# A change to a kernel

A Trainium2 kernel in Tile for eight cores. Each change is traced through the code before it is run; then its result is given, and at the end why.

## The inputs

From the reference program:

~~~python
kernel_name = 'mk_sandwich_d2_jaxref_r8_517e64'
~~~

The reference program's inputs, by name, type and shape, before any split over the cores:

~~~text
L0_attn_x: bfloat16 [4, 1024, 128]
L0_attn_Wq: bfloat16 [128, 128]
L0_attn_bq: bfloat16 [128]
L0_attn_Wk: bfloat16 [128, 128]
L0_attn_bk: bfloat16 [128]
L0_attn_Wv: bfloat16 [128, 128]
L0_attn_bv: bfloat16 [128]
L0_attn_Wo: bfloat16 [128, 128]
L0_attn_bo: bfloat16 [128]
L0_ffn_Wg: bfloat16 [16, 128]
L0_ffn_W1: bfloat16 [16, 128, 128]
L0_ffn_W2: bfloat16 [16, 64, 128]
L0_ffn_Ws1: bfloat16 [128, 256]
L0_ffn_Ws2: bfloat16 [128, 128]
L1_attn_norm_w: bfloat16 [128]
L1_attn_skip_w: bfloat16 [256, 128]
L1_attn_in_w: bfloat16 [256, 128]
L1_attn_conv_w: bfloat16 [256, 1, 4]
L1_attn_conv_b: bfloat16 [256]
L1_attn_Wd1: bfloat16 [64, 256]
L1_attn_Wd2_w: bfloat16 [256, 64]
L1_attn_Wd2_b: bfloat16 [256]
L1_attn_WB: bfloat16 [16, 256]
L1_attn_WC: bfloat16 [16, 256]
L1_attn_A_log: bfloat16 [256, 16]
L1_attn_W_D: bfloat16 [256]
L1_attn_out_w: bfloat16 [128, 256]
L1_ffn_gate_w: bfloat16 [8, 128]
L1_ffn_w1: bfloat16 [8, 341, 128]
L1_ffn_w2: bfloat16 [8, 341, 128]
L1_ffn_w3: bfloat16 [8, 128, 341]
~~~

## The kernel

This version passes the check below. Parts that the changes do not touch are left out, as marked.

~~~python
import numpy as np
from concourse import mybir
import concourse.bass as bass
from concourse.libnrt import PhysicalAddress, get_dma_mask_from_physical, logical_to_physical_core_id
dt = mybir.dt
AF = mybir.ActivationFunctionType
OP = mybir.AluOpType
F32, F16, BF, I32 = dt.float32, dt.float16, dt.bfloat16, dt.int32
EPS = 1e-5
HID = 341
HT = (114, 114, 113)
WOWN = 2 * 342 + 384
def input_shard_spec():
    chip = ("core_a", "core_b", "hbm")
    return {
        "L0_attn_x": (("core_a", "core_b"), "hbm", None),
        "L1_attn_skip_w": ("hbm", None),
        "L1_attn_Wd2_w": ("hbm", None),
        "L1_attn_Wd2_b": ("hbm",),
        "L1_attn_A_log": ("hbm", None),
        "L1_attn_W_D": ("hbm",),
        "L1_attn_out_w": (None, "hbm"),
# ... lines 23 to 26 left out
def _constants():
# ... lines 28 to 40 left out
    ]
    cat = lambda xs: np.concatenate([np.asarray(x, dtype=np.float16) for x in xs], axis=1)
    return cat(early), cat(late)
def _phys(arm, r):
    return logical_to_physical_core_id(arm.logical - arm.logical % 8 + r, arm.node_id_4, trn_type="TRN2")
def _engines(mask):
    return [e for e in range(16) if mask >> e & 1]
def _bits(es):
    return sum(1 << e for e in es)
def kernel(tc, ins, outs):
    nc = tc.nc
    V, S, G, T, SY = nc.vector, nc.scalar, nc.gpsimd, nc.tensor, nc.sync
    POOL = mybir.EngineType.Pool
# ... lines 54 to 61 left out
    oth0 = (1 - half) * 128
    def bc(ap, shape):
        return ap.to_broadcast(shape)
    import contextlib
    with contextlib.ExitStack() as es:
        ET = mybir.EngineType
        es.enter_context(tc.manual_schedule(engines={ET.PE, ET.Activation, ET.DVE, ET.Pool}))
        W = es.enter_context(tc.sbuf_pool(name="w", bufs=1))
        st = es.enter_context(tc.sbuf_pool(name="st", bufs=2))
        def wt(shape, d, name):
            return W.tile(shape, d, name=name)
        EXPLN = "natural_log_exp_and_others"
        zero = wt([128, 640], BF, "zero")
        V.memset(zero[:].bitcast(F32), 0.0)
        epsc = wt([128, 3], F32, "epsc")
        V.memset(epsc[:, 0:1], EPS)
        V.memset(epsc[:, 1:2], EPS * EPS)
        V.memset(epsc[:, 2:3], EPS / 4096.0 ** 2)
        ones = wt([1, 128], BF, "ones")
        V.memset(ones[:], 1.0)
        x0 = wt([128, 4, 128], BF, "x0")
        tv = lambda ap: ap.rearrange("p (q t) -> p t q", t=4)
        seq_ = lambda ap: ap.rearrange("p (q t) -> p q t", t=4)
        tmaj = lambda ap: ap.rearrange("p (t q) -> p q t", t=4)
        SY.dma_start(out=x0[:], in_=ins["L0_attn_x"][0].rearrange("(p t) f -> p t f", t=4))
        ke = wt([128, 416], F16, "ke")
        S.dma_start(out=ke[:], in_=early_d[:, :])
# ... lines 89 to 148 left out
        wown = wt([128, WOWN], BF, "wown")
        wall = wt([128, 8, WOWN], BF, "wall")
        s_mine = wt([128, 128], F16, "s_mine")
        s_peer = wt([128, 128], F16, "s_peer")
# ... lines 153 to 156 left out
        ysum = wt([128, 512], F32, "ysum")
        fin = wt([128, 4, 128], BF, "fin")
        gath = wt([128, 2, 8, 256], BF, "gath")
        vexp = wt([128, 4, 4, 4, 32], F16, "vexp")
# ... lines 161 to 169 left out
        cc = es.enter_context(tc.collective(
            replica_groups=[list(range(8))],
            shared_outs=[wall[:], s_peer[:], xfull[:], ysum[:], gath[:]],
            sems=6))
        sem_w, sem_s, sem_x, sem_y, *sem_g = cc.sems
        def pair_send(sem, jobs, both):
            for arm in tc.SwitchCoreId([POOL], n=256):
# ... lines 177 to 181 left out
                for r in ranks:
# ... lines 183 to 187 left out
                    d, s_ = jobs(me, r)
                    tr.append(bass.RemoteDMATransfer(
                        dma_engine_mask=_bits(free), srcs=[s_],
                        dsts=[bass.Dst(d, rid=pa.rid, pnc=pa.pnc, write_sem=sem.sem)],
                        alu_op=bass.HOSTGEN_ALU_COPY))
                cc.remote_dma_fused(tr)
        GRP = ((0, 1), (2, 3))
        shift = wt([128, 4], F32, "shift")
        def stats(src, ts):
            b6 = st.tile([128, 2, 6], F32, name="b6", bufs=4)
            mv = st.tile([128, 2, 2], F32, name="mv", bufs=6)
            for k, t in enumerate(ts):
                V.bn_stats(b6[:, k, :], src(t))
            for k in range(2):
                V.bn_aggr(mv[:, k, :], b6[:, k, :])
            return mv
        def rstd(mv, scale=1.0, col=0):
            lv = st.tile([128, 2], F32, name="lv", bufs=4)
            rr = st.tile([128, 2], F32, name="rr", bufs=8)
            S.activation(lv[:], mv[:, :, 1], AF.Ln, bias=epsc[:, col : col + 1], scale=scale)
            S.activation(rr[:], lv[:], AF.Exp, scale=-0.5)
            return rr
        def neg_mr(e, mv, r):
            o = st.tile([128, 2], F32, name="nm", bufs=8)
            if e is V:
                V.scalar_tensor_tensor(o[:], mv[:, :, 0], -1.0, r[:], OP.mult, OP.mult)
            else:
                G.tensor_tensor(o[:], mv[:, :, 0], r[:], OP.mult)
                G.tensor_scalar(o[:], o[:], -1.0, None, OP.mult)
            return o
        def post(src, x_prev, name, acc, eps_col=0, **kw):
            first = []
            for ts in GRP:
                mv = stats(src, ts)
                first.append((mv, rstd(mv, col=eps_col)))
            xn = W.tile([128, 4, 128], F32, name=name)
            res = []
            for (mv, r), ts in zip(first, GRP):
                for k, t in enumerate(ts):
                    V.scalar_tensor_tensor(xn[:, t, :], src(t), r[:, k : k + 1], x_prev[:, t, :], OP.mult, OP.add)
                mv2 = stats(lambda t: xn[:, t, :], ts)
                res.append((mv2, rstd(mv2, **kw)))
            for (mv, r), ts in zip(first, GRP):
                nm = neg_mr(G, mv, r)
                sl = shift[:, ts[0] : ts[0] + 2]
                if acc == 0:
                    G.tensor_copy(sl, nm[:])
                else:
                    G.tensor_tensor(sl, sl, nm[:], OP.add)
            return xn, res
        def normed(x, res, out_, engines):
            for (mv, r), ts in zip(res, GRP):
                nm = neg_mr(V, mv, r)
                for k, t in enumerate(ts):
                    e = engines[t]
                    if e is S:
                        S.activation(out_[:, t, :], x[:, t, :], AF.Identity, bias=nm[:, k : k + 1], scale=r[:, k : k + 1])
                    else:
                        e.tensor_scalar(out_[:, t, :], x[:, t, :], r[:, k : k + 1], nm[:, k : k + 1], OP.mult, OP.add)
        with tc.psum_pool(name="p1", bufs=1) as P1, tc.sbuf_pool(name="wk1", bufs=2) as wk:
            def trp(d=F16):
                return P1.tile([128, 1024] if d != F32 else [128, 512], d, name="tr", tag="tr", bufs=2)
            def mmp(shape):
                return P1.tile(shape, F32, name="mm", tag="mm", bufs=6)
            def warm(n):
                z = mmp([128, 512])
                for _ in range(n):
                    T.matmul(z[:], lhsT=zero[:, 0:128], rhs=zero[:, 128:640], start=True, stop=True)
            warm(8)
            res = []
            for ts in GRP:
                mv = stats(lambda t: x0[:, t, :], ts)
                res.append((mv, rstd(mv)))
            G.tensor_copy(bqkf[:], bqk[:])
            hmaskf = wt([128, 4], F32, "hmaskf")
            G.tensor_copy(hmaskf[:], hmask)
            xh = wk.tile([128, 4, 128], F16, name="xh")
            normed(x0, res, xh, (V, S, V, V))
            G.tensor_copy(ident32[:], ident)
            wT = wt([128, 4, 128], BF, "wT")
            p = trp(BF)
            for i in (1, 0, 2, 3):
                T.transpose(p[:, i * 128 : (i + 1) * 128], wqkvo[:, i, :], identb[:])
# ... lines 271 to 276 left out
            xT = wk.tile([128, 512], F16, name="xT")
# ... lines 278 to 282 left out
            for c in range(4):
                T.matmul(zv[:, c, :], lhsT=xT[:, c * 128 : (c + 1) * 128], rhs=wT[:, 2, :], start=c == 0, stop=False, skip_group_check=True)
                T.matmul(zv[:, c, :], lhsT=ones[:], rhs=bvo[:, 0, :], start=False, stop=c == 3, skip_group_check=True)
            def feat(i, z):
                ee = wk.tile([128, 512], F32, name="fe")
                rr = wk.tile([128, 512], F32, name="fr")
                S.activation(ee[:], z[:], AF.Exp, bias=bqk[:, i : i + 1])
                if i:
                    V.tensor_scalar(rr[:], z[:], bqkf[:, i : i + 1], 0.0, OP.add, OP.max)
                else:
                    S.activation(rr[:], z[:], AF.Relu, bias=bqk[:, i : i + 1])
                o = wk.tile([128, 512], F16, name="qk%d" % i)
                V.scalar_tensor_tensor(o[:], ee[:], 1.0, rr[:], OP.min, OP.add)
                return o
            kT = feat(1, zk)
            warm(4)
# ... lines 299 to 302 left out
            vt = wk.tile([128, 4, 128], F16, name="vt")
            S.activation(vt[:], zv[:], AF.Copy, scale=1.0 / 16)
            S.activation(wT[:, 3, :], pw[:, 384:512], AF.Copy, scale=16.0)
            qx = wk.tile([128, 4, 512], F16, name="qx")
# ... lines 307 to 311 left out
            kt = wk.tile([128, 4, 128], F16, name="kt")
# ... lines 313 to 316 left out
            ssb = wk.tile([128, 3, 128], F16, name="ssb")
            oT = mmp([128, 512])
            cm4 = bc(cmask.unsqueeze(1), [128, 4, 128])
            KIND = "DPAAPAADPAAPDPAD"
            def scores(n):
                c, g = divmod(n, 4)
                sc = mmp([128, 4, 128])
                T.matmul(sc[:], lhsT=kT[32 * g : 32 * g + 32, c * 128 : (c + 1) * 128],
                         rhs=qx[32 * g : 32 * g + 32, :, c * 128 : (c + 1) * 128], start=True, stop=True)
                sm = wk.tile([128, 4, 128], F16, name="sm", bufs=8)
                if KIND[n] == "D":
                    V.tensor_tensor(sm[:], sc[:], cm4, OP.mult)
                else:
                    sf = wk.tile([128, 4, 128], F16, name="sf", bufs=6)
                    S.activation(sf[:], sc[:], AF.Copy)
                    (G if KIND[n] == "P" else V).tensor_tensor(sm[:], sf[:], cm4, OP.mult)
                return sm
            def values(n, sm):
                c, g = divmod(n, 4)
                for hh in range(4):
                    T.matmul(oT[32 * g : 32 * g + 32, c * 128 : (c + 1) * 128], lhsT=vexp[:, c, g, hh, :],
                             rhs=sm[:, hh, :], start=(c == 0 and hh == 0), stop=False, skip_group_check=True)
            sms = []
            for n in range(4):
                sms.append(scores(n))
            spx = mmp([128, 4, 128])
            for c in (3, 0, 1, 2):
                for cc_ in range(c + 1):
                    T.matmul(spx[:, c, :], lhsT=kt[:, cc_, :], rhs=vt[:, cc_, :], start=(c == 3 and cc_ == 0), stop=cc_ == c, skip_group_check=True)
            wps = trp(F32)
            for n in range(4, 22, 2):
                if n < 16:
                    sms.append(scores(n))
                    sms.append(scores(n + 1))
                else:
                    for _ in range(2):
                        T.matmul(wps[:], lhsT=zero[:, 0:128], rhs=zero[:, 128:640], start=True, stop=True)
                if n == 4:
                    V.tensor_tensor(s_mine[:], spx[:, 3, :], bmask, OP.mult)
                    pair_send(sem_s, lambda me, r: (s_peer[:], s_mine[:]), False)
                if n == 8:
                    V.tensor_tensor(ssb[:], spx[:, 0:3, :], bc(bmask.unsqueeze(1), [128, 3, 128]), OP.mult)
                if n == 18:
                    for c in range(1, 4):
                        T.matmul(oT[:, c * 128 : (c + 1) * 128], lhsT=ssb[:, c - 1, :], rhs=qT[:, c * 128 : (c + 1) * 128],
                                 start=False, stop=False, skip_group_check=True)
                if n >= 6:
                    values(n - 6, sms[n - 6])
                    values(n - 5, sms[n - 5])
            cc.wait_inc(sem_s, 16, acquire=[s_peer[:]])
            spre = wk.tile([128, 128], F16, name="spre")
            V.tensor_scalar(spre[:], s_peer[:], flag[:, 0:1], None, OP.mult)
            T.matmul(oT[:], lhsT=spre[:], rhs=qT[:], start=False, stop=True, skip_group_check=True)
            oTs = wk.tile([128, 512], F16, name="oTs")
            S.activation(oTs[:], oT[:], AF.Copy)
            ao = mmp([128, 4, 128])
            for t in range(4):
                T.matmul(ao[:, t, :], lhsT=ones[:], rhs=bvo[:, 1, :], start=t == 0, stop=False, skip_group_check=True)
            for t in range(4):
                T.matmul(ao[:, t, :], lhsT=tv(oTs[:])[:, t, :], rhs=wT[:, 3, :], start=False, stop=t == 3, skip_group_check=True)
            p = trp(BF)
            T.transpose(p[:, 0:16], wg[:], identb[0:16, 0:16])
# ... lines 379 to 383 left out
            for k in range(2):
                p = P1.tile([128, 1024], BF, name="mm", tag="mm", bufs=6)
                for i in range(3):
                    T.transpose(p[:, i * 114 : i * 114 + HT[i]], wn[0 : HT[i], k, i, :], identb[0 : HT[i], 0 : HT[i]])
                wp.append(p)
            p3 = P1.tile([128, 1024], BF, name="mm", tag="mm", bufs=6)
            for i in range(3):
# ... lines 391 to 394 left out
            G.memset(cT8[:].bitcast(F32), 0.0)
            x1, res = post(lambda t: ao[:, t, :], x0, "x1", 0)
            S.preload_act_table_set("silu_and_others")
            xh = wk.tile([128, 4, 128], F32, name="xh32")
            normed(x1, res, xh, (V, G, V, G))
            def hilo(pp, xT, xlo):
                for g in range(2):
                    ps = pp[g][:, 0:256].rearrange("p (t q) -> p t q", t=2)
                    if g:
                        S.activation(tv(xT[:])[:, 2:4, :], ps, AF.Copy)
                    else:
                        V.tensor_copy(tv(xT[:])[:, 0:2, :], ps)
                    V.tensor_tensor(tv(xlo[:])[:, 2 * g : 2 * g + 2, :], ps, tv(xT[:])[:, 2 * g : 2 * g + 2, :], OP.subtract)
            def logits(lg, xT, xlo, w):
                for t in range(4):
                    T.matmul(lg[:, t, :], lhsT=tv(xT[:])[:, t, :], rhs=w, start=t == 0, stop=False, skip_group_check=True)
                    T.matmul(lg[:, t, :], lhsT=tv(xlo[:])[:, t, :], rhs=w, start=False, stop=t == 3, skip_group_check=True)
            pp = [trp(F32), trp(F32)]
            for t in range(4):
                T.transpose(pp[t // 2][:, t % 2 * 128 : t % 2 * 128 + 128], xh[:, t, :], ident32[:])
            xT = wk.tile([128, 512], F16, name="xT")
            xlo = wk.tile([128, 512], F16, name="xlo")
# ... lines 417 to 419 left out
            csb = wk.tile([128, 4, 512], F16, name="csb", bufs=1)
            def front(j):
                gp, up = mmp([128, 512]), mmp([128, 512])
                if j == 8:
                    lhs = (ws1[:, 128:256], ws1[:, 0:128])
                else:
                    lhs = [w1[:, u, 2 * j : 2 * j + 2, :].rearrange("p a b -> p (a b)") for u in (1, 0)]
                T.matmul(gp[:], lhsT=lhs[0], rhs=xT[:], start=True, stop=True)
                T.matmul(up[:], lhsT=lhs[1], rhs=xT[:], start=True, stop=True)
                sg = wk.tile([128, 512], F16, name="sg", bufs=4)
                S.activation(sg[:], gp[:], AF.Silu)
                h0[j] = wk.tile([128, 512], F16, name="h0", bufs=5)
                return lambda: V.tensor_tensor(h0[j][:], up[:], sg[:], OP.mult)
            def weigh(j):
                hts[j] = wk.tile([128, 512], F16, name="hT", bufs=6)
                if j >= 4:
                    (G if j == 5 else V).tensor_tensor(hts[j][:], h0[j][:], csb[:, j - 4, :], OP.mult)
                    return
                cb_ = mmp([128, 512])
                T.matmul(cb_[:], lhsT=sel16[:, j * 128 : (j + 1) * 128], rhs=cT16[:], start=True, stop=True)
                if j % 2:
                    cs = wk.tile([128, 512], F16, name="cs", bufs=3)
# ... lines 442 to 445 left out
            def down(j):
                hT = h0[8] if j == 8 else hts[j]
                rw = ws2[:] if j == 8 else w2[:, j, :]
                for t in range(4):
                    T.matmul(mo[:, t, :], lhsT=tv(hT[:])[:, t, :], rhs=rw, start=(j == 8 and t == 0),
                             stop=(j == 7 and t == 3), skip_group_check=True)
            m8 = st.tile([128, 4, 8], F32, name="m8")
            d, th, k_, em, e_ = (st.tile([128, 4, 16], F32, name=n) for n in ("rd", "rth", "rk", "rem", "re"))
            den = st.tile([128, 4], F32, name="rden")
            cwt = st.tile([128, 4, 16], F16, name="rcw")
# ... lines 456 to 514 left out
            for i in range(2):
                p = trp()
                for k in range(4):
                    T.transpose(p[:, k * 128 : (k + 1) * 128], inwk[:, i, k, :], ident)
                pin.append(p)
            warm(8)
            S.activation(inT[:, 0].rearrange("p a b -> p (a b)"), pin[0][:, 0:512], AF.Copy)
            nwf = wt([128, 1], F32, "nwf")
            G.tensor_copy(nwf[:], wcol[:, 2:3])
            x2, res = post(lambda t: mo[:, t, :], x1, "x2", 1, scale=1.0 + EPS, col=1)
            p = P1.tile([128, 1024], BF, name="mm", tag="mm", bufs=6)
            T.transpose(p[:, 0:128], skw[:], identb[:])
# ... lines 527 to 534 left out
            xh = wk.tile([128, 4, 128], F16, name="xh")
            normed(x2, res, xh, (V, S, V, G))
            pq = [P1.tile([128, 1024], F16, name="mm", tag="mm", bufs=6) for _ in range(2)]
# ... lines 538 to 541 left out
            S.activation(inT[:, 1].rearrange("p a b -> p (a b)"), pin[1][:, 0:512], AF.Copy)
            pair_send(sem_x, lambda me, r: (xfull[:, 32 + 512 * (me % 2) : 32 + 512 * (me % 2) + 512], xm[:]), True)
            wd2T = wt([64, 128], BF, "wd2T")
            S.activation(wd2T[:], pm[0:64, 384:512], AF.Copy)
            pd = mmp([128, 2, 128])
            for i in range(2):
                T.matmul(pd[:, i, :], lhsT=wd1[:, i, :], rhs=wd2T[:], start=i == 0, stop=i == 1, skip_group_check=True)
            warm(8)
            wrep = wt([128, 2, 2, 8, 16], BF, "wrep")
# ... lines 551 to 554 left out
            S.activation(ael[:], pm[:, 320:336], AF.Exp)
            r3 = [(mv, rstd(mv)) for mv, _ in res]
            wdT = wt([128, 2, 128], F16, "wdT")
            V.tensor_copy(wdT[:], pd[:])
# ... lines 559 to 565 left out
            for (mv, r_), ts in zip(r3, GRP):
                r = st.tile([128, 2], F32, name="r4096", bufs=2)
                G.tensor_scalar(r[:], r_[:], 1.0 / 4096, None, OP.mult)
                nm = neg_mr(G, mv, r)
                for k, t in enumerate(ts):
                    G.tensor_scalar(xh3[:, t, :], x2[:, t, :], r[:, k : k + 1], nm[:, k : k + 1], OP.mult, OP.add)
            wdf = wt([128, 1], F32, "wdf")
            G.tensor_scalar(wdf[:], wcol[:, 1:2], 1.0 / 4096, None, OP.mult)
            wdiag = wt([128, 128], BF, "wdiag")
            G.tensor_scalar(wdiag[:], ident, wdf[:, 0:1], None, OP.mult)
            unflag = wt([128, 1], F32, "unflag")
            G.tensor_scalar(unflag[:], flag[:], -1.0, 1.0, OP.mult, OP.add)
            cc.wait_inc(sem_w, inc, acquire=[wall[:]])
        with tc.psum_pool(name="p2", bufs=1, reuse_waits="tile") as P2, tc.sbuf_pool(name="wk2", bufs=2, reuse_waits="tile") as wk:
            def db():
                return P2.tile([128, 1024], F32, name="db", tag="db", bufs=2)
            def xb_():
                return P2.tile([128, 1024], F32, name="xb", tag="xb", bufs=1)
            def mm2(o, lhs, src, first=True, last=True):
                for h in range(2):
                    T.matmul(o[:, h * 512 : (h + 1) * 512], lhsT=lhs, rhs=src(h), start=first, stop=last, skip_group_check=True)
            def warm(n):
                z = db()
                for _ in range(n):
                    T.matmul(z[:, 0:512], lhsT=zero[:, 0:128], rhs=zero[:, 128:640], start=True, stop=True)
            hs = lambda h: slice(h * 512, (h + 1) * 512)
            xs = wt([128, 2, 1024], F16, "xs")
            oo = [db(), db()]
            for h in range(2):
                for i in range(2):
                    for k in range(4):
                        T.matmul(oo[i][:, hs(h)], lhsT=inT[:, i, k, :], rhs=xfull[:, 29 + k + h * 512 : 29 + k + h * 512 + 512],
                                 start=k == 0, stop=k == 3, skip_group_check=True)
                    S.activation(xs[:, i, hs(h)], oo[i][:, hs(h)], AF.Silu, bias=cb[:, i : i + 1])
            S.preload_act_table_set("softplus")
            xsh = lambda i: (lambda h: xs[:, i, hs(h)])
            delta = wt([128, 1024], F16, "delta")
            dx = wt([128, 1024], F16, "dx")
            o = xb_()
            for h in range(2):
                for i in range(2):
                    T.matmul(o[:, hs(h)], lhsT=wdT[:, i, :], rhs=xs[:, i, hs(h)], start=i == 0, stop=i == 1, skip_group_check=True)
            rep = [wt([128, 1024], F16, "rep%d" % b) for b in range(2)]
            ro = []
            for b in range(2):
                q = P2.tile([128, 1024], F32, name="yps", tag="yps", bufs=1) if b else db()
                for i in range(2):
                    mm2(q, wrep[:, i, b].rearrange("p a b -> p (a b)"), xsh(i), i == 0, i == 1)
                ro.append(q)
            for h in range(2):
                S.activation(delta[:, hs(h)], o[:, hs(h)], AF.Softplus, bias=wcol[:, 0:1])
            S.preload_act_table_set("exp_and_others")
            V.tensor_scalar(rep[0][:], ro[0][:], 1.0 / 64, None, OP.mult)
# ... lines 619 to 622 left out
            def dpsum(j):
                dps[j] = db()
                if j < 4:
                    for _ in range(2):
                        T.matmul(dps[j][:, 0:512], lhsT=zero[:, 0:128], rhs=zero[:, 128:640], start=True, stop=True, skip_group_check=True)
                mm2(dps[j], sel_all[:, j * 128 : (j + 1) * 128], lambda h: delta[:, hs(h)])
            def decay(j):
                ab[j] = wk.tile([128, 1024], F32, name="ab", bufs=6)
                S.activation(ab[j][:], dps[j][:], AF.Exp, scale=aneg[:, j : j + 1])
            def xspread(j):
                xb[j] = wk.tile([128, 1024], F16, name="xbs", bufs=10)
                SY.dma_start(out=xb[j][:], in_=dx[8 * j : 8 * j + 8, :].unsqueeze(1).to_broadcast([8, 16, 1024]))
            for j in range(1, 11):
                xspread(j)
            def inject(e, j):
                bb[j] = wk.tile([128, 1024], F16, name="bb", bufs=5)
                e.tensor_tensor(bb[j][:], xb[j][:], rep[0][:], OP.mult)
            def project(e, j):
                pr[j] = wk.tile([128, 1024], F16, name="pr", bufs=6)
                e.tensor_tensor(pr[j][:], hh[j][:], rep[1][:], OP.mult)
            def reduce(j):
                mm2(yps, rbig[:, 120 - 8 * j : 248 - 8 * j], lambda h: pr[j][:, hs(h)], False, False)
            o, q = db(), xb_()
            ab[0] = wk.tile([128, 1024], F32, name="ab", bufs=6)
            bb[0] = wk.tile([128, 1024], F16, name="bb", bufs=5)
            hh[0] = wk.tile([128, 1024], F16, name="hh", bufs=5)
            for h in range(2):
                T.matmul(o[:, hs(h)], lhsT=sel_all[:, 0:128], rhs=delta[:, hs(h)], start=True, stop=True, skip_group_check=True)
                T.matmul(q[:, hs(h)], lhsT=sel_all[:, 0:128], rhs=dx[:, hs(h)], start=True, stop=True, skip_group_check=True)
                S.activation(ab[0][:, hs(h)], o[:, hs(h)], AF.Exp, scale=aneg[:, 0:1])
                V.tensor_tensor(bb[0][:, hs(h)], q[:, hs(h)], rep[0][:, hs(h)], OP.mult)
                V.tensor_tensor_scan(hh[0][:, hs(h)], ab[0][:, hs(h)], bb[0][:, hs(h)], hh[0][:, 511:512] if h else 0.0, OP.mult, OP.add)
            inject(G, 1)
            dpsum(1)
            decay(1)
            S.activation(rep[1][:], ro[1][:], AF.Copy, scale=1.0 / 64)
            yps = P2.tile([128, 1024], F32, name="yps", tag="yps", bufs=1)
# ... lines 660 to 664 left out
            hh[1] = wk.tile([128, 1024], F16, name="hh", bufs=5)
            V.tensor_tensor_scan(hh[1][:], ab[1][:], bb[1][:], 0.0, OP.mult, OP.add)
            for j in range(16):
                if j + 5 < 16:
# ... lines 669 to 672 left out
                if j > 1:
                    hh[j] = wk.tile([128, 1024], F16, name="hh", bufs=5)
                    if j < 15:
                        V.tensor_tensor_scan(hh[j][:], ab[j][:], bb[j][:], 0.0, OP.mult, OP.add)
                    else:
                        for h in range(2):
                            V.tensor_tensor_scan(hh[j][:, hs(h)], ab[j][:, hs(h)], bb[j][:, hs(h)], hh[j][:, 511:512] if h else 0.0, OP.mult, OP.add)
                            if h == 0:
                                pr[14] = wk.tile([128, 1024], F16, name="pr", bufs=6)
                                V.tensor_tensor(pr[14][:, 512:1024], hh[14][:, 512:1024], rep[1][:, 512:1024], OP.mult)
                        G.tensor_tensor(pr[14][:, 0:512], hh[14][:, 0:512], rep[1][:, 0:512], OP.mult)
                if 2 <= j < 14 and j % 2 == 0:
                    inject(V, j + 2)
                if j in (4, 8, 12):
                    project(V, j - 1)
                if 2 <= j <= 10 and j % 2 == 0:
                    inject(G, j + 5)
                if j % 4 != 3 and j != 14:
                    project(G, j)
                if j == 0:
                    inject(G, 5)
                if j == 13:
                    o = db()
                    mm2(o, skT[:], lambda h: xfull[:, 32 + h * 512 : 32 + (h + 1) * 512])
                    gate = wt([128, 1024], F16, "gate")
                    S.preload_act_table_set("silu_and_others")
                    S.activation(gate[:], o[:], AF.Silu)
                    S.preload_act_table_set(EXPLN)
                if j == 3:
                    mm2(yps, wdiag[:], lambda h: xs[:, 0, hs(h)], True, False)
                if j >= 4:
                    reduce(j - 4)
                if j == 15:
                    reduce(12)
                    reduce(13)
                if j >= 13:
                    warm(3 if j < 15 else 1)
            reduce(14)
            pr15 = wk.tile([128, 1024], F16, name="pr", bufs=6)
            yg2 = wk.tile([128, 1024], F16, name="yg2")
            for h in range(2):
                V.tensor_tensor(pr15[:, hs(h)], hh[15][:, hs(h)], rep[1][:, hs(h)], OP.mult)
                T.matmul(yps[:, hs(h)], lhsT=rbig[:, 0:128], rhs=pr15[:, hs(h)], start=False, stop=True, skip_group_check=True)
            for h in range(2):
                V.tensor_tensor(yg2[:, hs(h)], yps[:, hs(h)], gate[:, hs(h)], OP.mult)
                o = P2.tile([128, 4, 128], F32, name="db", tag="db", bufs=2)
                for t in range(4):
                    T.matmul(o[:, t, :], lhsT=tv(yg2[:, hs(h)])[:, t, :], rhs=outT[:], start=t == 0, stop=t == 3, skip_group_check=True)
                S.activation(ypart[:, 4 * h : 4 * h + 4 - h, :], o[:, 0 : 4 - h, :], AF.Copy)
                if h:
                    V.tensor_copy(ypart[:, 7, :], o[:, 3, :])
            yflat = ypart[:].rearrange("p a b -> p (a b)")
            pair_send(sem_y, lambda me, r: (ysum[:], yflat[:, 512 * (r % 2) : 512 * (r % 2) + 512]), False)
            V.scalar_tensor_tensor(zq_[:], ypart[:, 0:4, :], unflag[:, 0:1], xh3[:], OP.mult, OP.add)
            V.scalar_tensor_tensor(zq_[:], ypart[:, 4:8, :], flag[:, 0:1], zq_[:], OP.mult, OP.add)
            cc.wait_inc(sem_y, 16, acquire=[ysum[:]])
        with tc.psum_pool(name="p3", bufs=1, reuse_waits="tile") as P3, tc.sbuf_pool(name="wk3", bufs=2, reuse_waits="tile") as wk:
            def mm3(shape, d=F32):
                return P3.tile(shape, d, name="m3", tag="m3", bufs=7)
            def warm(n):
                z = mm3([128, 512])
                for _ in range(n):
                    T.matmul(z[:], lhsT=zero[:, 0:128], rhs=zero[:, 128:640], start=True, stop=True)
            warm(30)
            zz = wt([128, 4, 128], F32, "zz")
            ys = ysum[:].rearrange("p (t f) -> p t f", t=4)
            for sl in (slice(0, 2), slice(2, 4)):
                V.tensor_tensor(zz[:, sl, :], zq_[:, sl, :], ys[:, sl, :], OP.add)
            x3, res = post(lambda t: zz[:, t, :], x2, "x3", 2, 2)
            S.preload_act_table_set("silu_and_others")
            x4 = wt([128, 4, 128], F32, "x4")
            normed(x3, res, x4, (V, G, V, G))
            pp = [mm3([128, 512]), mm3([128, 512])]
            for t in range(4):
                T.transpose(pp[t // 2][:, t % 2 * 128 : t % 2 * 128 + 128], x4[:, t, :], ident32[:])
            xT = wk.tile([128, 512], F16, name="xT")
            xlo = wk.tile([128, 512], F16, name="xlo")
            warm(3)
            hilo(pp, xT, xlo)
            fo = P3.tile([128, 4, 128], F32, name="fo", tag="fo", bufs=1)
            items = [divmod(n, 3) + (None,) for n in range(18)]
            for u in range(2):
                items += [divmod(n, 3) + (u,) for n in range(18, 24)]
            NI = len(items)
            def wide(n):
                return 512 if items[n][2] is None else 256
            def toks(ap, u):
                return ap[:] if u is None else tv(ap[:])[:, 2 * u : 2 * u + 2, :]
            def proj(n, col, src):
                e, i, u = items[n]
                h = mm3([128, 512])
                o = h[0 : HT[i], 0 : wide(n)]
                if u is not None:
                    o = o.rearrange("p (t q) -> p t q", t=2)
                T.matmul(o, lhsT=wall[:, e, col + i * 114 : col + i * 114 + HT[i]], rhs=toks(src, u), start=True, stop=True)
                return h
            def gatep(n):
                return proj(n, 0, xT)
            xrs = {}
            rsb = wt([128, 6, 512], F16, "rsb")
            def route(e):
                if e > 1:
                    xr = wk.tile([128, 512], F16, name="xr", bufs=3)
                    (G if e % 2 else V).tensor_tensor(xr[:], rsb[:, e - 2, :], xT[:], OP.mult)
                    xrs[e] = xr
                    return
                rb = mm3([128, 512])
                T.matmul(rb[:], lhsT=sel8[:, e * 128 : (e + 1) * 128], rhs=cT8[:], start=True, stop=True)
                xr = wk.tile([128, 512], F16, name="xr", bufs=3)
                S.activation(xr[:], rb[:], AF.Copy)
                xrs[e] = xr
            def upp(n):
                e = items[n][0]
                return proj(n, 342, xrs[e] if e > 1 else xT)
            def fdown(n, ac):
                e, i, u = items[n]
                m = HT[i]
                for k in range(4 if u is None else 2):
                    t = k if u is None else 2 * u + k
                    lhs = tv(ac[0:m, :])[:, t, :] if u is None else ac[0:m, k * 128 : (k + 1) * 128]
                    T.matmul(fo[:, t, :], lhsT=lhs, rhs=wall[0:m, e, 684 + i * 128 : 684 + (i + 1) * 128],
                             start=(n == 0 and t == 0), stop=(n == NI - 1 and t == 3), skip_group_check=True)
            sgs = {}
            def silu(n):
                m, w = HT[items[n][1]], wide(n)
                sgs[n] = wk.tile([128, 512], F16, name="sg", bufs=4)
                S.activation(sgs[n][0:m, 0:w], h1s.pop(n)[0:m, 0:w], AF.Silu)
            h1s, h2s = {0: gatep(0)}, {}
            lg = mm3([128, 4, 8])
            h2s[0] = upp(0)
            logits(lg, xT, xlo, gwT)
            silu(0)
            for n in (1, 2):
                h1s[n] = gatep(n)
                h2s[n] = upp(n)
            m8 = st.tile([128, 4, 8], F32, name="m8")
            for t in range(4):
                V.max(m8[:, t, :], lg[:, t, :])
            d_ = st.tile([128, 4], F32, name="d_")
            th = st.tile([128, 4], F32, name="th")
            w2_ = st.tile([128, 4], F32, name="w2_")
            k1_ = st.tile([128, 4, 8], F32, name="k1_")
            k2_ = st.tile([128, 4, 8], F32, name="k2_")
            cwt = st.tile([128, 4, 8], F16, name="rcw8")
            V.tensor_tensor(d_[:], m8[:, :, 0], m8[:, :, 1], OP.subtract)
            V.tensor_tensor(k1_[:], lg[:], bc(m8[:, :, 0:1], [128, 4, 8]), OP.is_ge)
            V.tensor_tensor(k2_[:], lg[:], bc(m8[:, :, 1:2], [128, 4, 8]), OP.is_ge)
            S.activation(th[:], d_[:], AF.Tanh, scale=0.5)
            silu(1)
            V.tensor_scalar(w2_[:], th[:], -0.5, 0.5, OP.mult, OP.add)
            V.tensor_tensor(k1_[:], k1_[:], bc(th[:].unsqueeze(2), [128, 4, 8]), OP.mult)
            V.tensor_tensor(k2_[:], k2_[:], bc(w2_[:].unsqueeze(2), [128, 4, 8]), OP.mult)
            V.tensor_tensor(cwt[:], k1_[:], k2_[:], OP.add)
            p = mm3([128, 1024], F16)
            for t in range(4):
                T.transpose(p[0:8, t * 128 : (t + 1) * 128], cwt[:, t, :], ident)
            S.activation(seq_(cT8[0:8, :]), tmaj(p[0:8, 0:512]), AF.Copy)
            silu(2)
            for q in range(6):
                SY.dma_start(out=rsb[:, q, :], in_=cT8[q + 2 : q + 3, :].unsqueeze(1).to_broadcast([1, 128, 512]))
            h1s[3] = gatep(3)
            LAG = 4
            acs = {}
            for n in range(NI + LAG):
                if n < NI:
                    e, i, u = items[n]
                    m, w = HT[i], wide(n)
                    if n not in sgs:
                        silu(n)
                    h2 = h2s.pop(n) if n in h2s else upp(n)
                    ac = wk.tile([128, 512], F16, name="hT", bufs=LAG + 2)
                    V.tensor_tensor(ac[0:m, 0:w], h2[0:m, 0:w], sgs.pop(n)[0:m, 0:w], OP.mult)
                    if n < 2:
                        route(n)
                    if e < 2:
                        a2 = wk.tile([128, 512], F16, name="hT2", bufs=LAG + 2)
                        (V if e else G).tensor_tensor(a2[0:m, :], ac[0:m, :], xrs[e][0:m, :], OP.mult)
                        ac = a2
                    acs[n] = ac
                    if n and n + 3 < NI:
                        h1s[n + 3] = gatep(n + 3)
                    if i == 0 and e and e + 1 not in xrs and e < 7:
                        route(e + 1)
                if n >= LAG:
                    fdown(n - LAG, acs.pop(n - LAG))
            S.preload_act_table_set(EXPLN)
            yv = wt([128, 4, 128], F32, "yv")
            incs = []
            last = []
            for ts in GRP:
                mv = stats(lambda t: fo[:, t, :], ts)
                last.append((mv, rstd(mv)))
            for u, ((mv, r), ts) in enumerate(zip(last, GRP)):
                nm = neg_mr(V, mv, r)
                for k, t in enumerate(ts):
                    V.scalar_tensor_tensor(yv[:, t, :], fo[:, t, :], r[:, k : k + 1], x3[:, t, :], OP.mult, OP.add)
                nm2 = st.tile([128, 2], F32, name="nm2")
                V.tensor_tensor(nm2[:], nm[:], shift[:, ts[0] : ts[0] + 2], OP.add)
                for k, t in enumerate(ts):
                    if k:
                        S.activation(fin[:, t, :], yv[:, t, :], AF.Identity, bias=nm2[:, k : k + 1])
                    else:
                        V.tensor_scalar(fin[:, t, :], yv[:, t, :], nm2[:, k : k + 1], None, OP.add)
                incs.append(cc.remote_dma_broadcast_einops(
                    gath[:, u], fin[:, 2 * u : 2 * u + 2, :].rearrange("p a b -> p (a b)"), remote_sem=sem_g[u], repeat="R p f -> S p R f"))
            orow = outs[0].rearrange("b n f -> (b n) f").rearrange("(r p u v) f -> p u r (v f)", r=8, p=128, u=2)
            for u in range(2):
                cc.wait_inc(sem_g[u], incs[u], acquire=[gath[:, u]])
                for k in range(2):
                    (S if k else SY).dma_start(out=orow[:, u, 4 * k : 4 * k + 4, :], in_=gath[:, u, 4 * k : 4 * k + 4, :])
~~~

## The check

Each version is built for the chip and then run in the instruction-level simulator with its race detector on. The run must end, and the outputs must be finite and agree with the reference within bounds. A version can fail by a data race, a semaphore race, a deadlock, NaN or inf, wrong values, a read of memory that it has not written, or a refusal by the build. The simulator fills memory that was never written with NaN and refuses most reads of bytes that still belong to an earlier tile. Tile gives a tile its slot at its first write; tiles of one tag take their slots in the order in which the code first writes them, while other ready work may be reordered; a deadlock over slots is found when the kernel is built. The race detector takes semaphore waits and drains, with what follows from them, as order. Queue order serves between TensorE's matmuls and transposes, except in the row-tile case below; on another engine it does not order a compute instruction's write after an earlier compute instruction's read, whatever the distance. It also counts as data races, when nothing orders them, two engines on one PSUM bank and 32-partition quadrant, reads included; two matmuls from different row tiles of one tiling mode into one bank and quadrant; and two Pool instructions in which different Q7 cores both read or both write the same 16 partitions, the cores being counted from each operand's start partition. A wait on an engine's compute instruction covers its earlier compute instructions. Most reads of SBUF or PSUM bytes last written under another tensor's name are refused, padding included.

## Change 1, to the kernel above

~~~diff
--- before.py
+++ after.py
@@ -237,13 +237,13 @@
             return xn, res
         def normed(x, res, out_, engines):
             for (mv, r), ts in zip(res, GRP):
-                nm = neg_mr(V, mv, r)
+                nm = neg_mr(V, mv, r) if S in [engines[t] for t in ts] else None
                 for k, t in enumerate(ts):
                     e = engines[t]
                     if e is S:
                         S.activation(out_[:, t, :], x[:, t, :], AF.Identity, bias=nm[:, k : k + 1], scale=r[:, k : k + 1])
                     else:
-                        e.tensor_scalar(out_[:, t, :], x[:, t, :], r[:, k : k + 1], nm[:, k : k + 1], OP.mult, OP.add)
+                        e.tensor_scalar(out_[:, t, :], x[:, t, :], mv[:, k, 0:1], r[:, k : k + 1], OP.subtract, OP.mult)
         with tc.psum_pool(name="p1", bufs=1) as P1, tc.sbuf_pool(name="wk1", bufs=2) as wk:
             def trp(d=F16):
                 return P1.tile([128, 1024] if d != F32 else [128, 512], d, name="tr", tag="tr", bufs=2)
@@ -728,7 +728,7 @@
             cc.wait_inc(sem_y, 16, acquire=[ysum[:]])
         with tc.psum_pool(name="p3", bufs=1, reuse_waits="tile") as P3, tc.sbuf_pool(name="wk3", bufs=2, reuse_waits="tile") as wk:
             def mm3(shape, d=F32):
-                return P3.tile(shape, d, name="m3", tag="m3", bufs=7)
+                return P3.tile(shape, d, name="m3", tag="m3", bufs=6)
             def warm(n):
                 z = mm3([128, 512])
                 for _ in range(n):
@@ -749,10 +749,10 @@
             xlo = wk.tile([128, 512], F16, name="xlo")
             warm(3)
             hilo(pp, xT, xlo)
-            fo = P3.tile([128, 4, 128], F32, name="fo", tag="fo", bufs=1)
-            items = [divmod(n, 3) + (None,) for n in range(18)]
+            fo = [P3.tile([128, 2, 128], F32, name="fo", tag="fo", bufs=2) for _ in range(2)]
+            items = [divmod(n, 3) + (None,) for n in range(12)]
             for u in range(2):
-                items += [divmod(n, 3) + (u,) for n in range(18, 24)]
+                items += [divmod(n, 3) + (u,) for n in range(12, 24)]
             NI = len(items)
             def wide(n):
                 return 512 if items[n][2] is None else 256
@@ -790,8 +790,8 @@
                 for k in range(4 if u is None else 2):
                     t = k if u is None else 2 * u + k
                     lhs = tv(ac[0:m, :])[:, t, :] if u is None else ac[0:m, k * 128 : (k + 1) * 128]
-                    T.matmul(fo[:, t, :], lhsT=lhs, rhs=wall[0:m, e, 684 + i * 128 : 684 + (i + 1) * 128],
-                             start=(n == 0 and t == 0), stop=(n == NI - 1 and t == 3), skip_group_check=True)
+                    T.matmul(fo[t // 2][:, t % 2, :], lhsT=lhs, rhs=wall[0:m, e, 684 + i * 128 : 684 + (i + 1) * 128],
+                             start=(n == 0 and t % 2 == 0), stop=(e == 7 and i == 2 and t % 2 == 1), skip_group_check=True)
             sgs = {}
             def silu(n):
                 m, w = HT[items[n][1]], wide(n)
@@ -830,6 +830,20 @@
             silu(2)
             for q in range(6):
                 SY.dma_start(out=rsb[:, q, :], in_=cT8[q + 2 : q + 3, :].unsqueeze(1).to_broadcast([1, 128, 512]))
+            x3s = wt([128, 4, 128], F32, "x3s")
+            cen = wt([128, 4, 128], F32, "cen")
+            def newton(mv):
+                y, t_, u_, nm = (st.tile([128, 2], F32, name="nw%d" % i, bufs=1) for i in range(4))
+                G.tensor_scalar(nm[:], mv[:, :, 0], -1.0, None, OP.mult)
+                G.tensor_scalar(u_[:], mv[:, :, 1], EPS, None, OP.add)
+                G.tensor_scalar(y[:].bitcast(I32), u_[:].bitcast(I32), -0.5, 1597463007.0, OP.mult, OP.add)
+                G.tensor_scalar(u_[:], u_[:], -0.5, None, OP.mult)
+                for _ in range(3):
+                    G.tensor_tensor(t_[:], y[:], y[:], OP.mult)
+                    G.tensor_tensor(t_[:], t_[:], u_[:], OP.mult)
+                    G.tensor_scalar(t_[:], t_[:], 1.5, None, OP.add)
+                    G.tensor_tensor(y[:], y[:], t_[:], OP.mult)
+                return y, nm
             h1s[3] = gatep(3)
             LAG = 4
             acs = {}
@@ -853,26 +867,30 @@
                         h1s[n + 3] = gatep(n + 3)
                     if i == 0 and e and e + 1 not in xrs and e < 7:
                         route(e + 1)
+                    if n == 8:
+                        for t in range(4):
+                            G.tensor_scalar(x3s[:, t, :], x3[:, t, :], shift[:, t : t + 1], None, OP.add)
+                    if n == 29:
+                        mv0 = stats(lambda t: fo[0][:, t, :], (0, 1))
+                        r0 = newton(mv0)
+                    if n == 32:
+                        for k in range(2):
+                            S.activation(cen[:, k, :], fo[0][:, k, :], AF.Identity, bias=r0[1][:, k : k + 1])
                 if n >= LAG:
                     fdown(n - LAG, acs.pop(n - LAG))
             S.preload_act_table_set(EXPLN)
-            yv = wt([128, 4, 128], F32, "yv")
             incs = []
-            last = []
-            for ts in GRP:
-                mv = stats(lambda t: fo[:, t, :], ts)
-                last.append((mv, rstd(mv)))
-            for u, ((mv, r), ts) in enumerate(zip(last, GRP)):
-                nm = neg_mr(V, mv, r)
-                for k, t in enumerate(ts):
-                    V.scalar_tensor_tensor(yv[:, t, :], fo[:, t, :], r[:, k : k + 1], x3[:, t, :], OP.mult, OP.add)
-                nm2 = st.tile([128, 2], F32, name="nm2")
-                V.tensor_tensor(nm2[:], nm[:], shift[:, ts[0] : ts[0] + 2], OP.add)
-                for k, t in enumerate(ts):
-                    if k:
-                        S.activation(fin[:, t, :], yv[:, t, :], AF.Identity, bias=nm2[:, k : k + 1])
-                    else:
-                        V.tensor_scalar(fin[:, t, :], yv[:, t, :], nm2[:, k : k + 1], None, OP.add)
+            for u in range(2):
+                if u:
+                    mv = stats(lambda t: fo[1][:, t, :], (0, 1))
+                    r = rstd(mv)
+                    for k in range(2):
+                        V.tensor_scalar(cen[:, 2 + k, :], fo[1][:, k, :], mv[:, k, 0:1], None, OP.subtract)
+                else:
+                    r = r0[0]
+                for k in range(2):
+                    t = 2 * u + k
+                    V.scalar_tensor_tensor(fin[:, t, :], cen[:, t, :], r[:, k : k + 1], x3s[:, t, :], OP.mult, OP.add)
                 incs.append(cc.remote_dma_broadcast_einops(
                     gath[:, u], fin[:, 2 * u : 2 * u + 2, :].rearrange("p a b -> p (a b)"), remote_sem=sem_g[u], repeat="R p f -> S p R f"))
             orow = outs[0].rearrange("b n f -> (b n) f").rearrange("(r p u v) f -> p u r (v f)", r=8, p=128, u=2)
~~~

### Trace

1. The diff, in order.
- `normed`: `nm` is made only for a group that holds S; other engines now use `mv[:, k, 0:1]` and `r[:, k : k + 1]` with subtract, mult.
- `mm3`: tag `m3` goes from 7 to 6 slots.
- `fo`: one bank becomes two tiles `[128, 2, 128]`, tag `fo`, 2 slots.
- `items`: wide items are 0..11 (experts 0..3); experts 4..7 are done once per token half `u`.
- `fdown`: writes `fo[t // 2]`, with new start and stop flags.
- `x3s`, `cen`, `newton`: new SBUF tiles and a Pool rsqrt.
- Loop: new work at n == 8, 29, 32.
- Tail: `yv`, `nm2` and group 0's tail `rstd` go; `fin` is built from `cen`, `r` and `x3s`.

2. `normed`. For `(V, S, V, V)` group 0 gets `nm` and group 1 gets None; only `e is S` reads `nm`. For `(V, G, V, G)` both are None and no S branch runs. For `(V, S, V, G)` group 0 holds S. The value (x - mean) * r equals x * r - mean * r. Both pointer scalars are F32 in SBUF, as the Trainium skill's Vector page wants two of one dtype. Is `mv` overwritten before this later read? The tag has 6 slots and `post` takes four; a slot returns only after all accessors, and none of the readers waits on a later `mv`. Closed.

3. PSUM space. Each tile takes a bank: 6 + 2 = 8 banks, against 7 + 1 before. The Trainium skill's PSUM page gives 8 banks of 2 KiB per partition. It fits.

4. Do 6 `m3` slots suffice before the loop? Write order: gate 0, up 0, `lg`, gate 1, up 1, gate 2, up 2, making seven. `silu(0)` stands before gate 1 and needs only gate 0, so the seventh can have that slot. Then `p` needs a slot: `silu(1)` frees gate 1, and the two `is_ge` reads free `lg`, both before the transposes in the dataflow. Live are up 0, gate 2, up 1, up 2 and `p`: five. `h1s[3] = gatep(3)` is the sixth. No cycle.

5. `m3` in the loop. At n = 3: gates 3, 4, 5, then `upp(3)`, then `gatep(6)`: at most five. At n = 0 and 1 `route` adds `rb` while up tiles are being consumed; `rb` depends on `cT8`, and up 0 is freed by V with no need of `rb`. The last trips only shrink. Closed.

6. Item table. `items` has 12 + 2 * 12 = 36 entries. Items 0..11 are e = 0..3 wide; 12..23 are e = 4, 5, 6, 7 at u = 0; 24..35 are e = 4, 5, 6, 7 at u = 1. `e < 2` is always wide, so the full-width `a2` multiply is still covered by written columns.

7. `fdown` flags. Item 0 has t = 0..3, so t = 0 starts `fo[0]` and t = 2 starts `fo[1]`; columns t = 1 and 3 follow on clear bits and overwrite. `stop` falls on item 23 with t = 1 for `fo[0]` and item 35 with t = 3 for `fo[1]`. Consistent.

8. `stats` on `fo[0]` at n == 29: `fdown(23)` is issued at trip 27, so all of `fo[0]`'s writes come earlier in the code, and later `fdown` calls write `fo[1]`, another bank. `cen` columns 0, 1 are written at n == 32 before the tail reads them. `x3s` at n == 8 reads `x3` and `shift`, both written in `post`. Every new name has a writer before its reader.

9. `newton`: four tiles `nw0`..`nw3`, one call, one slot each. The seed is u_int * -0.5 + 1597463007 in fp32; its rounding is far below what three Newton steps correct. All operands are in SBUF, so Pool may read them. No finding here.

10. `route` with the new item order. The tile is `xr = wk.tile([128, 512], F16, name="xr", bufs=3)`, unchanged in both branches, so one tag of three slots. Calls: e = 0 at n = 0, e = 1 at n = 1, then `if i == 0 and e and e + 1 not in xrs and e < 7: route(e + 1)`. So e = 2 at n = 3, 3 at n = 6, 4 at n = 9, 5 at n = 12, 6 at n = 15, 7 at n = 18. At n = 24 and later every expert is already in `xrs`, so nothing is rebuilt.

11. When are these tiles released? Readers are `proj(n, 342, xrs[e] if e > 1 else xT)` and the `a2` multiply for e < 2. xr 2 is last read by `upp(8)`, xr 3 by `upp(11)`. xr 4 is read by `upp(12..14)` and again by `upp(24..26)`; xr 5 by `upp(15..17)` and `upp(27..29)`; xr 6 by `upp(18..20)` and `upp(30..32)`. So when xr 7 is first written, are all three slots held by 4, 5 and 6? Yes: 0..3 have gone, and each of 4, 5, 6 has readers at n >= 24.

12. Can those later readers run first? `tc.manual_schedule(engines={ET.PE, ET.Activation, ET.DVE, ET.Pool})` keeps TensorE in code order. `upp(21)` reads `xrs[7]` and stands before `upp(24)`. For e = 7, `route` writes on G. So G's write of xr 7 needs a slot; the earliest release is after `upp(26)`; `upp(26)` stands behind `upp(21)`; `upp(21)` needs xr 7. That is a cycle, with no timing in it.

13. Did the earlier item list avoid this? There, only e = 6 and 7 were split, so only xr 6 and 7 lived across the halves, within three slots. Splitting e = 4..7 needs four at once. The count agrees with the passing constant.

14. Weighing. The forecast is a deadlock over the `xr` slots, certain on every schedule that keeps the PE order and found at build. Race, value and NaN suspicions closed above; the integer-viewed Pool arithmetic in `newton` is the only other item a builder might object to, and no printed line shows a refusal.

Verdict before the run: it deadlocks (chance of passing: 3 in 100).

### Result

The version deadlocked.

~~~text
concourse.bass_interp.DeadlockException: Deadlock detected!
Tile xr_2518 (needed by I-2519, InstTensorTensor from kernel.py::776) is waiting for a slot of tag 'xr' (without tag= or offset=, a tile's tag is its name) of pool 'wk3' (bufs=3); all of that tag's slots are held by xr_2408, xr_2446, xr_2484.
If the tiles on a line above must be live at the same time, raise bufs= for their tag or give some of them another tag.
Core 0, ins I-2545, InstMatmult from kernel.py::767 deadlocked waiting for instruction I-2519, InstTensorTensor from kernel.py::776 to complete in instruction I-2545
Core 0, ins I-2547, InstTensorTensor from kernel.py::858 deadlocked waiting for instruction I-2545, InstMatmult from kernel.py::767 to complete in instruction I-2547
Core 0, ins I-2549, InstMatmult from kernel.py::767 deadlocked waiting for instruction I-2545, InstMatmult from kernel.py::767 to start in instruction I-2549
Core 0, ins I-2550, InstMatmult from kernel.py::793 deadlocked waiting for instruction I-2549, InstMatmult from kernel.py::767 to start in instruction I-2550
Core 0, ins I-2551, InstMatmult from kernel.py::793 deadlocked waiting for instruction I-2550, InstMatmult from kernel.py::793 to start in instruction I-2551
Core 0, ins I-2555, InstMatmult from kernel.py::767 deadlocked waiting for instruction I-2519, InstTensorTensor from kernel.py::776 to complete in instruction I-2555
Core 0, ins I-2555, InstMatmult from kernel.py::767 deadlocked waiting for instruction I-2549, InstMatmult from kernel.py::767 to start in instruction I-2555
Core 0, ins I-2555, InstMatmult from kernel.py::767 deadlocked waiting for instruction I-2551, InstMatmult from kernel.py::793 to start in instruction I-2555
Core 0, ins I-2557, InstTensorTensor from kernel.py::858 deadlocked waiting for instruction I-2555, InstMatmult from kernel.py::767 to complete in instruction I-2557
Core 0, ins I-2557, InstTensorTensor from kernel.py::858 deadlocked waiting for instruction I-25
~~~

## Trying a fix

Steps 10 to 13 found it. `xr_2518`, written by I-2519, is expert 7's tile; `xr_2408`, `xr_2446` and `xr_2484` are those of experts 4, 5 and 6. I-2545 is the matmul of `upp(21)`. Four live tiles need `bufs=4`, in both branches of `route`.

~~~diff
--- before.py
+++ after.py
@@ -773,5 +773,5 @@
             def route(e):
                 if e > 1:
-                    xr = wk.tile([128, 512], F16, name="xr", bufs=3)
+                    xr = wk.tile([128, 512], F16, name="xr", bufs=4)
                     (G if e % 2 else V).tensor_tensor(xr[:], rsb[:, e - 2, :], xT[:], OP.mult)
                     xrs[e] = xr
@@ -779,5 +779,5 @@
                 rb = mm3([128, 512])
                 T.matmul(rb[:], lhsT=sel8[:, e * 128 : (e + 1) * 128], rhs=cT8[:], start=True, stop=True)
-                xr = wk.tile([128, 512], F16, name="xr", bufs=3)
+                xr = wk.tile([128, 512], F16, name="xr", bufs=4)
                 S.activation(xr[:], rb[:], AF.Copy)
                 xrs[e] = xr
~~~

Experts 4 to 7 now take the slots of experts 0 to 3, whose last readers all stand before item 12, so no first write waits for the second half. The extra slot costs 1 KiB per partition of SBUF, which likely fits. The six `m3` slots still suffice by the trace's count. The main remaining risk is a fault the deadlock hid, such as the integer view in `newton`. Chance of passing: 82 in 100.

The patched version passed the check.

The pass confirms that four `xr` slots suffice for the check, and settles the forecast's doubt about the integer view in `newton`; the patched version was not run on a chip. The patch cures the fault and adds no order. It gives up 1 KiB of SBUF per partition and no part of the change. Building the tiles again for the second half would also do, at the price of repeated multiplies.

## Why change 1 failed

A slot returns only after all of its tile's accessors, here the last reader, and once all of the tag's slots are held by tiles whose last readers are all on one in-order engine, that engine must not need the next tile before it reaches the last reader of one of the holders. The first half of this comes from the tile rules and the message, the second from `tc.manual_schedule`, which keeps TensorE in code order. Before the change only experts 6 and 7 were split, so two long-lived tiles fitted in three slots.

On a chip. The build stops while the instructions are being ordered, so no program exists and nothing reaches a chip.

The trace in hindsight. The forecast was right, by the real cause. Steps 10 to 13 decided it, and their `route` calls, second readers and order on TensorE recount correctly.

Step 4 is false in one clause: "both before the transposes in the dataflow". The transposes read `cwt`, which comes from `k1_`, `k2_`, `th` and `w2_`. Only the two `is_ge` reads are upstream; `silu(1)` merely stands earlier in the code. The conclusion survives, because releasing `lg` alone gives `p` a slot.

The pass of the patched version, with only the `xr` count changed, settles for this check the doubts about six `m3` slots and the integer-viewed arithmetic in `newton`.

To carry over. When a loop is split so that a second pass rereads tiles built once in the first, count the tiles whose last reader moved into the second pass and compare that with the tag's `bufs`, then see whether an in-order engine needs the next tile before it reaches those last readers.
